# A change to a kernel

A Trainium2 kernel in raw Bass for eight cores. Each change is traced through the code before it is run; then its result is given, and at the end why.

## The inputs

From the reference program:

~~~python
kernel_name = 'mk_seq_preln_d1_jaxref_1024_676e24'
def setup_inputs(seed: int = 0):
    np.random.seed(seed)
    _w = jnp.asarray
    def _L0_attn_setup():
        import jax, jax.numpy as jnp
        import numpy as np
        key = jax.random.key(seed)
        k1, k2, k3 = jax.random.split(key, 3)
        B, S, D, N = (2, 2048, 1024, 16)
        H = D // N
        x = jax.random.normal(k1, (B, S, D), dtype=jnp.float32)
        W_qkv = jax.random.normal(k2, (N, D, 3 * H), dtype=jnp.float32) / np.sqrt(D).astype(np.float32)
        W_out = jax.random.normal(k3, (N, H, D), dtype=jnp.float32) / np.sqrt(D).astype(np.float32)
        return {'x': x, 'W_qkv': W_qkv, 'W_out': W_out}
    _L0_attn_in = _L0_attn_setup()
    def _L0_ffn_setup():
        import jax, jax.numpy as jnp
        import numpy as np
        B, S, D = (4, 2048, 1024)
        N_EXPERTS, EXPERT_SIZE = (16, 256)
        WIDTH = N_EXPERTS * EXPERT_SIZE
        key = jax.random.key(seed)
        k_x, k_w1, k_w2, k_g = jax.random.split(key, 4)
        x = jax.random.normal(k_x, (B, S, D), dtype=jnp.float32)
        w1 = jax.random.normal(k_w1, (D, WIDTH), dtype=jnp.float32) / np.sqrt(D).astype(np.float32)
        b1 = jnp.zeros((WIDTH,), dtype=jnp.float32)
        w2 = jax.random.normal(k_w2, (WIDTH, D), dtype=jnp.float32) / np.sqrt(WIDTH).astype(np.float32)
        b2 = jnp.zeros((D,), dtype=jnp.float32)
        return {'x': x, 'w1': w1, 'b1': b1, 'w2': w2, 'b2': b2}
    _L0_ffn_in = _L0_ffn_setup()
    _d = {
        "L0_attn_x": _L0_attn_in["x"],
        "L0_attn_W_qkv": _L0_attn_in["W_qkv"],
        "L0_attn_W_out": _L0_attn_in["W_out"],
        "L0_ffn_w1": _L0_ffn_in["w1"],
        "L0_ffn_b1": _L0_ffn_in["b1"],
        "L0_ffn_w2": _L0_ffn_in["w2"],
        "L0_ffn_b2": _L0_ffn_in["b2"],
    }
    _x0 = _d["L0_attn_x"]
    _d["L0_attn_x"] = jax.random.normal(jax.random.fold_in(jax.random.key(seed), 1), (8, 2048, 1024), dtype=_x0.dtype)
    del _x0
    return _d
~~~

## The kernel

This version passes the check below.

~~~python
import numpy as np
from contextlib import ExitStack
import concourse.bass as bass
import concourse.mybir as mybir
from concourse.bass_utils import run_bass_kernel_spmd
F32 = mybir.dt.float32
BF16 = mybir.dt.bfloat16
AF = mybir.ActivationFunctionType
ALU = mybir.AluOpType
AP = bass.AP
S = 2048
D = 1024
NH = 16
HD = 64
NPAIR = NH // 2
TC = 16
DC = 8
W1N = 4096
NWW = 32
TF = 512
NG = S // TF
EPS = 1e-5
NEG = -1e10
STEPS = [(qb, j) for qb in range(4) for j in range(4 * qb + 4)]
NST = len(STEPS)
NSTEP = NPAIR * NST
NP = 8
NCAST, CAST = 16, 4
STATS0 = {270: (0, 0), 271: (1, 0), 272: (2, 0), 273: (3, 0),
          300: (0, 1), 301: (1, 1), 302: (2, 1), 303: (3, 1)}
PLAG = 2
ORDER = """
    ppfff - fffab ff
    pppppppp ff ffff ab ff pp pppp pppppppp
    ppfff ff fffa bfff ffp pfpppp pppp ppff pppp pp
    pppp ppffff
    ffff aff bfff ffpp fpppp pppp ppfpf pfff pppp fff
    ffpp pff pff pf f ppppppp
""".split()
ORDER_6 = """
    ppf fff fabff pp
    pppppp f ffff ab ff pp pp ppffppp
    ppppppp ff ff fafb ff fpppp ppfp ppp pppp pp
    ppp pppfpp
    - - ab ff pfp pfppfp pppp ppv vpp pppp
    vpppv vp pppv v vpp ppp
""".split()
ORDER_7 = """
    ppvvvvvvvv - ab fffppfpppp
    ppffff fffffa bfff pp pppp ppv vvv vvvv
    pppppp ppff fff fffa bfff ffpp ppfff pp pppp pp
    p pppppvpp
    ppp p v vab - ppvp pppv v pppppp ppv
    pvpp ppppp ppp - - ppppp
""".split()
ORDERS = [ORDER] * (NPAIR - 2) + [ORDER_6, ORDER_7]
assert all(len(o) == NST for o in ORDERS)
def pv_half(i):
    return 2 * (i // 4) + i % 2, i % 4 // 2
def in_order():
    num = {"p": -PLAG, "f": 0, "a": -1, "b": -1, "v": 0}
    end = {"p": 2 * NSTEP, "f": 64 * (NPAIR - 1), "a": 4 * NPAIR, "b": 4 * NPAIR, "v": 32}
    rows = []
    for n in range(NSTEP + 1):
        row = []
        for what in ORDERS[n // NST][n % NST].strip("-") if n < NSTEP else "p" * PLAG + "ab":
            if 0 <= num[what] < end[what]:
                row.append((what, num[what]))
            num[what] += 1
        rows.append(row)
    return rows
ITEMS = in_order()
FILLS = [(w, i // (16 if w == "f" else 8)) for row in ITEMS for w, i in row
         if w == "f" and i % 16 == 0 or w == "v" and i % 8 == 0]
FILL_BEFORE = dict(zip(FILLS[1:], FILLS))
LAST = [n for n in range(NSTEP) if STEPS[n % NST][1] == 4 * STEPS[n % NST][0] + 3]
def step_cols(n):
    pair, si = divmod(n, NST)
    qb, j = STEPS[si]
    qlo = max(128 * j, 512 * qb)
    return pair, qb, j, qlo, 512 * (qb + 1) - qlo, qlo - 512 * qb
def build_program():
    nc = bass.Bass("TRN2", target_bir_lowering=False)
    x_d = nc.dram_tensor("x", [S, D], F32, kind="ExternalInput")
    wqk_d = nc.dram_tensor("wqk", [NPAIR, 128, DC * 256], F32, kind="ExternalInput")
    wv_d = nc.dram_tensor("wv", [2, 128, DC * 512], F32, kind="ExternalInput")
    wout_d = nc.dram_tensor("wout", [NH, HD, D], F32, kind="ExternalInput")
    w1_d = nc.dram_tensor("w1", [D, W1N], F32, kind="ExternalInput")
    b1_d = nc.dram_tensor("b1", [128, NWW], F32, kind="ExternalInput")
    w2_d = nc.dram_tensor("w2", [W1N, D], F32, kind="ExternalInput")
    b2_d = nc.dram_tensor("b2", [1, D], F32, kind="ExternalInput")
    identf_d = nc.dram_tensor("identf", [128, 128], F32, kind="ExternalInput")
    maskd_d = nc.dram_tensor("maskd", [128, 290], F32, kind="ExternalInput")
    y_d = nc.dram_tensor("y", [S, D], F32, kind="ExternalOutput")
    w1b_d = nc.dram_tensor("w1b", [8, 128, DC * 512], BF16, kind="Internal")
    w2b_d = nc.dram_tensor("w2b", [128, NWW * D], BF16, kind="Internal")
    with ExitStack() as ctx:
        def sb(name, shape, dt):
            return ctx.enter_context(nc.sbuf_tensor(name, shape, dt))
        def sem(name):
            return ctx.enter_context(nc.semaphore(name))
        x_sb = sb("x_sb", [128, TC, D], F32)
        lnf_sb = sb("lnf_sb", [128, DC, S], BF16)
        wstage = sb("wstage", [128, 8, 1024], BF16)
        identb = sb("identb_sb", [128, 128], BF16)
        maskd = sb("maskd_sb", [128, 290], BF16)
        b1c_sb = sb("b1c_sb", [128, NWW], F32)
        with nc.sbuf_tensor("wqk0_sb", [128, DC * 256], BF16) as wqk0_sb:
            pass
        b2_sb = sb("b2_sb", [128, D], F32)
        wbq_sb = sb("wbq_sb", [128, 4 * NH * 4, 2], F32)
        lntm_sb = sb("lntm_sb", [128, 4, D], BF16)
        bst_sb = sb("bst_sb", [128, 2, 12], F32)
        bst0_sb = sb("bst0_sb", [128, 4, 18], F32)
        bag_sb = sb("bag_sb", [128, 16, 2], F32)
        rsd_sb = sb("rsd_sb", [128, 16, 2], F32)
        rec_sb = sb("rec_sb", [128, 8], F32)
        rw_sb = sb("rw_sb", [128, 8, 2], F32)
        cst_sb = sb("cst_sb", [128, 2], F32)
        actx = ExitStack()
        def asb(name, shape, dt):
            return actx.enter_context(nc.sbuf_tensor(name, shape, dt))
        v_all = asb("v_all", [128, TC, NPAIR, 132], BF16)
        qpair = asb("qpair", [128, 2, S], BF16)
        with nc.sbuf_tensor("k0_sb", [128, S], BF16):
            with nc.sbuf_tensor("wf_sb", [128, 3, 2048], F32) as wf_sb:
                pass
            with nc.sbuf_tensor("wout_sb", [128, DC, D], BF16) as wout_sb:
                pass
        kpair = asb("kpair", [128, 2, S], BF16)
        p_sb = asb("p_sb", [128, NP, 1024], BF16)
        obf_sb = asb("obf_sb", [128, 2, 8, 128], BF16)
        ones_sb = asb("ones_sb", [128, 128], BF16)
        wv7_sb = asb("wv7_sb", [128, DC, 128], BF16)
        wtmp_sb = asb("wtmp_sb", [128, 4 * NH * 4], F32)
        actx.close()
        w2hi_sb = sb("w2hi_sb", [128, 16, D], BF16)
        h1_sb = sb("h1_sb", [128, NWW, TF], BF16)
        lnf2_sb = sb("lnf2_sb", [128, 2, DC, TF], BF16)
        with nc.psum_tensor([128, 8, 1024], BF16) as arenab:
            pass
        arena = ctx.enter_context(nc.psum_tensor([128, 8, 512], F32))
        AR = 8 * 512
        def bankap(b, n=512, row0=0, rows=128):
            return AP(arena, row0 * AR + b * 512, [[AR, rows], [1, n]])
        def w2ap(ww, col):
            if ww < 16:
                return AP(lnf_sb, ww * D + col, [[16 * D, 128], [1, 512]])
            return AP(w2hi_sb, (ww - 16) * D + col, [[16 * D, 128], [1, 512]])
        def slotap(s, dims):
            return AP(wstage, s * 1024, [[8 * 1024, 128]] + dims)
        x_in = [sem(f"x_in{c}") for c in range(TC)]
        cst_in, mask_in, b1_in = sem("cst_in"), sem("mask_in"), sem("b1_in")
        wout_in = [sem(f"wout_in{i}") for i in range(4)]
        wv0_in = [sem(f"wv0_in{i}") for i in range(2)]
        wv1_in, wv7_in = sem("wv1_in"), sem("wv7_in")
        wqk0_in = sem("wqk0_in")
        wqk_in = [sem(f"wqk_in{i}") for i in range(4)]
        w1_cast, w2_cast = sem("w1_cast"), sem("w2_cast")
        w1b_in = [sem(f"w1b_in{i}") for i in range(2)]
        w2b_in = [sem(f"w2b_in{i}") for i in range(4)]
        b2_in, y_out = sem("b2_in"), sem("y_out")
        pe_wb, pe_tp, pe_v, pe_qk = sem("pe_wb"), sem("pe_tp"), sem("pe_v"), sem("pe_qk")
        pe_s, pe_fh, pe_f = sem("pe_s"), sem("pe_fh"), sem("pe_f")
        pe_pvh, pe_pv = sem("pe_pvh"), sem("pe_pv")
        pe_th, pe_t = sem("pe_th"), sem("pe_t")
        pe_vh, pe_vl = sem("pe_vh"), sem("pe_vl")
        pe_f1, pe_f2 = sem("pe_f1"), sem("pe_f2")
        act_qk, act_w = sem("act_qk"), sem("act_w")
        act_rstd, act_lnf, act_v = sem("act_rstd"), sem("act_lnf"), sem("act_v")
        act_p = sem("act_p")
        dve_init, dve_wb, dve_st = sem("dve_init"), sem("dve_wb"), sem("dve_st")
        dve_ln, dve_q, dve_w = sem("dve_ln"), sem("dve_q"), sem("dve_w")
        dve_k, dve_o, dve_t = sem("dve_k"), sem("dve_o"), sem("dve_t")
        dve_v = sem("dve_v")
        dve_h1, dve_y = sem("dve_h1"), sem("dve_y")
        pool_b2, pool_ones = sem("pool_b2"), sem("pool_ones")
        def at(ins, of, value):
            ins._wait_ge(of, value)
            return ins
        def sync(e):
            for c in range(TC):
                if c == 4:
                    e.dma_start(
                        wf_sb[:, 0, :], AP(wqk_d, 0, [[DC * 256, 128], [1, DC * 256]])
                    ).then_inc(wqk0_in, 16)
                    for i in range(2):
                        e.dma_start(
                            wf_sb[:, 1 + i, :], AP(wv_d, 2048 * i, [[DC * 512, 128], [1, 2048]])
                        ).then_inc(wv0_in[i], 16)
                e.dma_start(
                    x_sb[:, c, :], AP(x_d, c * 128 * D, [[D, 128], [1, D]])
                ).then_inc(x_in[c], 16)
            e.dma_start(b1c_sb[:, :], b1_d.ap()).then_inc(b1_in, 16)
            def w1_load(n):
                e.dma_start(
                    slotap(4 * (n % 2), [[1, DC * 512]]),
                    AP(w1b_d, (n % 8) * 128 * DC * 512, [[DC * 512, 128], [1, DC * 512]]),
                ).then_inc(w1b_in[n % 2], 16)
            e.wait_ge(w1_cast, 16 * 32)
            for n in range(2):
                e.wait_ge(pe_f, 24 + 4 * n)
                w1_load(n)
            e.wait_ge(w2_cast, 16 * 32)
            e.wait_ge(pe_vl, 4)
            for i in range(4):
                if i == 2:
                    e.wait_ge(pe_pv, NSTEP)
                buf = lnf_sb if i < 2 else w2hi_sb
                e.dma_start(
                    AP(buf, (i % 2) * 8 * D, [[16 * D, 128], [1, 8 * D]]),
                    AP(w2b_d, i * 8 * D, [[NWW * D, 128], [1, 8 * D]]),
                ).then_inc(w2b_in[i], 16)
            for g in range(NG):
                for n in range(8 * g + 2, min(8 * g + 10, 8 * NG)):
                    e.wait_ge(pe_f1, 4 * (n - 2) + 4)
                    w1_load(n)
                for i in range(8 * g, 8 * g + 8):
                    e.wait_ge(dve_y, i + 1)
                    e.dma_start(
                        AP(y_d, (i // 2) * 128 * D + 512 * (i % 2), [[D, 128], [1, 512]]),
                        x_sb[:, i // 2, 512 * (i % 2):512 * (i % 2) + 512],
                    ).then_inc(y_out, 16)
            e.wait_ge(b1_in, 16)
            for c in range(TC):
                e.wait_ge(x_in[c], 16)
            for i in range(4):
                e.wait_ge(w2b_in[i], 16)
            for i in range(2):
                e.wait_ge(w1b_in[i], 16 * 16)
            e.wait_ge(y_out, 16 * 8 * NG)
        def gpsimd(e):
            e.dma_start(identb[:, :], identf_d.ap()).then_inc(cst_in, 16)
            e.memset(
                AP(v_all, 64, [[TC * NPAIR * 132, 128], [66, TC * NPAIR * 2], [1, 1]]), 1.0
            ).then_inc(pool_ones)
            e.wait_ge(x_in[11], 16)
            e.dma_start(maskd[:, :], maskd_d.ap()).then_inc(mask_in, 16)
            e.dma_start(
                slotap(4, [[384, DC], [1, 384]]),
                AP(wv_d, 128 * DC * 512, [[DC * 512, 128], [512, DC], [1, 384]]),
            ).then_inc(wv1_in, 16)
            e.wait_ge(x_in[TC - 1], 16)
            e.wait_ge(dve_w, 1)
            e.wait_ge(act_w, 2)
            for k in range(4):
                e.dma_start(
                    wout_sb[:, 2 * k:2 * k + 2, :],
                    AP(wout_d, k * 256 * D, [[D, 128], [128 * D, 2], [1, D]]),
                ).then_inc(wout_in[k], 16)
            e.dma_start(
                wv7_sb[:, :, :],
                AP(wv_d, 128 * DC * 512 + 384, [[DC * 512, 128], [512, DC], [1, 128]]),
            ).then_inc(wv7_in, 16)
            for n in range(1, NPAIR):
                if n <= 4:
                    e.wait_ge(pe_v, TC if n <= 2 else 2 * TC)
                else:
                    e.wait_ge(pe_f, 4 * (n - 4))
                e.dma_start(
                    slotap(2 * ((n - 1) % 4), [[1, DC * 256]]),
                    AP(wqk_d, n * 128 * DC * 256, [[DC * 256, 128], [1, DC * 256]]),
                ).then_inc(wqk_in[(n - 1) % 4], 16)
                if n == 4:
                    e.dma_start(b2_sb[:, :], AP(b2_d, 0, [[0, 128], [1, D]])).then_inc(b2_in, 16)
                for i in range(NCAST * max(n - 4, 0), NCAST * max(n - 3, 0)):
                    e.wait_ge(pe_s, CAST * i + 1)
                    if i < 32:
                        k, q = divmod(i, 4)
                        e.dma_start(
                            AP(w1b_d, k * 128 * DC * 512 + 1024 * q,
                               [[DC * 512, 128], [512, 2], [1, 512]]),
                            AP(w1_d, 512 * k + 256 * q * W1N,
                               [[W1N, 128], [128 * W1N, 2], [1, 512]]),
                        ).then_inc(w1_cast, 16)
                    else:
                        e.dma_start(
                            AP(w2b_d, (i - 32) * D, [[NWW * D, 128], [1, D]]),
                            AP(w2_d, (i - 32) * 128 * D, [[D, 128], [1, D]]),
                        ).then_inc(w2_cast, 16)
            e.wait_ge(b2_in, 16)
            for c in range(TC):
                e.wait_ge(dve_ln, TC + 4 * (c // 4) + 4)
                e.tensor_add(x_sb[:, c, :], x_sb[:, c, :], b2_sb[:, :]).then_inc(pool_b2)
            e.wait_ge(cst_in, 16)
            e.wait_ge(mask_in, 16)
            e.wait_ge(w1_cast, 16 * 32)
            e.wait_ge(w2_cast, 16 * 32)
            for i in range(4):
                e.wait_ge(wout_in[i], 16)
            e.wait_ge(wv1_in, 16)
            e.wait_ge(wv7_in, 16)
            for i in range(4):
                e.wait_ge(wqk_in[i], 32 if i < 3 else 16)
        def tensor(e):
            def transposes(buf, bank):
                for dc in range(DC):
                    mm = e.transpose(
                        AP(arenab, bank * 1024 + dc * 128, [[2 * AR, 128], [1, 128]]),
                        lntm_sb[:, buf, dc * 128:(dc + 1) * 128], identb[:, :])
                mm.then_inc(pe_tp)
            def ln1_transposes(c):
                e.wait_ge(dve_ln, c + 1)
                if c >= 2:
                    e.wait_ge(act_lnf, c - 1)
                transposes(c % 4, c % 2)
            def v_half(u):
                h, c = divmod(u, TC)
                if u == TC:
                    e.wait_ge(wv1_in, 16)
                if h == 0:
                    e.wait_ge(act_lnf, c + 1)
                for dc in range(DC):
                    if u == 0 and dc % 4 == 0:
                        e.wait_ge(act_w, dc // 4 + 1)
                    cols = 384 if h else 512
                    mm = e.matmul(
                        bankap(2 + u % 4, cols),
                        lnf_sb[:, dc, c * 128:(c + 1) * 128],
                        AP(wstage, 4 * h * 1024 + dc * cols, [[8 * 1024, 128], [1, cols]]),
                        start=(dc == 0), stop=(dc == DC - 1),
                        skip_group_check=True)
                    if dc == 0 and u >= 4:
                        at(mm, act_v, u - 3)
                mm.then_inc(pe_v)
            def qk_first(m):
                ch, dc = divmod(m, DC)
                g, isk = ch // 2, ch % 2
                if m == 0:
                    e.wait_ge(dve_w, 1)
                if dc == 0:
                    e.wait_ge(act_lnf, 4 * g + 4)
                if dc == 0 and ch >= 2:
                    e.wait_ge(act_qk, ch - 1)
                mm = e.matmul(
                    bankap(6 + isk),
                    wqk0_sb[:, dc * 256 + isk * 128:dc * 256 + isk * 128 + 128],
                    lnf_sb[:, dc, g * 512:(g + 1) * 512],
                    start=(dc == 0), stop=(dc == DC - 1), skip_group_check=True)
                if dc == DC - 1:
                    mm.then_inc(pe_qk)
            def qk(pair, m):
                g, u = divmod(m, 16)
                turn, dc = u // 8, u % 8
                done = 4 * (pair - 1) + g
                if m == 0:
                    e.wait_ge(wqk_in[(pair - 1) % 4], 16 * ((pair - 1) // 4 + 1))
                if u == 0 and done == 0:
                    e.wait_ge(act_qk, 8)
                for isk in range(2):
                    r = 64 * (isk ^ turn)
                    mm = e.matmul(
                        bankap(6 + isk),
                        AP(wstage, r * 8192 + ((pair - 1) % 4) * 2048 + dc * 256 + isk * 128,
                           [[8 * 1024, 64], [1, 128]]),
                        lnf_sb[r:r + 64, dc, g * 512:(g + 1) * 512],
                        start=(u == 0), stop=(u == 15), skip_group_check=True)
                    if u == 0 and done > 0:
                        fill_bank(mm, isk, ("f", done))
                    if u == 8 and isk == 0:
                        at(mm, pe_fh, done + 1)
                if u == 7:
                    mm.then_inc(pe_fh)
                if u == 15:
                    mm.then_inc(pe_f)
            def fill_bank(mm, bank, fill):
                what, i = FILL_BEFORE[fill]
                if what == "v":
                    at(mm, dve_v, i + 1)
                else:
                    at(mm, dve_k if bank else dve_q, i + 1)
            def v_last(m):
                i, q = divmod(m, 8)
                turn, half = q // 4, q % 4 // 2
                if m == 0:
                    e.wait_ge(wv7_in, 16)
                for dc in range(4 * (q % 2), 4 * (q % 2) + 4):
                    for b in range(2):
                        r, c = 64 * (b ^ turn), 4 * i + 2 * b + half
                        mm = e.matmul(
                            AP(arena, (6 + b) * 512 + 128 * half, [[AR, 128], [1, 128]]),
                            lnf_sb[r:r + 64, dc, c * 128:(c + 1) * 128],
                            wv7_sb[r:r + 64, dc, :],
                            start=(q == 0 and dc == 0), stop=(turn == 1 and dc == DC - 1),
                            skip_group_check=True)
                        if q == 0 and dc == 0:
                            fill_bank(mm, b, ("v", i))
                        elif q == 4 and dc == 0 and b == 0:
                            at(mm, pe_vh, i + 1)
                if q == 3:
                    mm.then_inc(pe_vh)
                if q == 7:
                    mm.then_inc(pe_vl)
            def score(n):
                pair, qb, j, qlo, w, off = step_cols(n)
                pr, bank = pair % 2, 2 * (n % 2)
                if j == 0 and pair == 0:
                    e.wait_ge(act_qk, 2 * qb + 2)
                elif j == 0:
                    e.wait_ge(dve_q, 4 * (pair - 1) + qb + 1)
                    e.wait_ge(dve_k, 4 * (pair - 1) + qb + 1)
                for h in range(2):
                    mm = e.matmul(
                        AP(arena, (bank + h) * 512 + off, [[AR, 128], [1, w]]),
                        kpair[h * 64:(h + 1) * 64, pr, j * 128:(j + 1) * 128],
                        qpair[h * 64:(h + 1) * 64, pr, qlo:qlo + w],
                        start=True, stop=True, skip_group_check=True)
                    if h == 0 and n >= 2:
                        at(mm, act_p, n - 1)
                if qlo == 128 * j:
                    if n == 0:
                        e.wait_ge(mask_in, 16)
                    for i in range(2):
                        for h in range(2):
                            mm = e.matmul(
                                AP(arena, (bank + h) * 512 + off + 64 * i, [[AR, 128], [1, 64]]),
                                maskd[h * 64:(h + 1) * 64, 128 * i:128 * i + 128],
                                identb[h * 64:(h + 1) * 64, h * 64:(h + 1) * 64],
                                start=False, stop=True, skip_group_check=True)
                mm.then_inc(pe_s)
            def pv(half):
                n, k = pv_half(half)
                pair, qb, j, _, _, off = step_cols(n)
                turn = k ^ (n // 2 & 1)
                if k == 0 and j == 0 and n > 0:
                    e.wait_ge(dve_t, 4 * pair + qb)
                if k == 0 and j == 4 * qb and pair == NPAIR - 1:
                    e.wait_ge(dve_v, qb + 1)
                for i in range(off // 128, 4):
                    for h in range(2):
                        r = 64 * (h ^ turn)
                        mm = e.matmul(
                            AP(arena, (4 + h) * 512 + 128 * i, [[AR, 128], [1, 65]]),
                            AP(p_sb, r * NP * 1024 + (n % NP) * 1024 + h * 512 + 128 * i - off,
                               [[NP * 1024, 64], [1, 128]]),
                            v_all[r:r + 64, j, pair, 66 * h:66 * h + 65],
                            start=(j == 0 and k == 0 and i == 0),
                            stop=(j == 4 * qb + i and k == 1), skip_group_check=True)
                        if h == 0 and i == off // 128 and k == 0:
                            at(mm, act_p, n + 1)
                        elif h == 0 and i == off // 128 and n % 2 == 0:
                            at(mm, pe_pvh, n + 2)
                mm.then_inc(pe_pv if k else pe_pvh)
            def o_tokens(ep, turn):
                for i in range(4):
                    for h in range(2):
                        r = 64 * (h ^ turn)
                        mm = e.matmul(
                            AP(arena, (4 + h) * 512 + 64 * i + r // 2, [[AR, 128], [1, 32]]),
                            obf_sb[r:r + 64, ep % 2, 4 * h + i, :],
                            maskd[r:r + 64, 256:288],
                            start=(turn == 0 and i == 0), stop=True, skip_group_check=True)
                        if h == 0 and i == 0 and turn == 0:
                            at(mm, dve_o, ep + 1)
                        elif h == 0 and i == 0:
                            at(mm, pe_th, ep + 1)
                mm.then_inc(pe_t if turn else pe_th)
            e.wait_ge(cst_in, 16)
            for c in range(4):
                ln1_transposes(c)
            for m in range(16):
                qk_first(m)
            for u in range(3):
                v_half(u)
            for c in range(4, TC, 2):
                ln1_transposes(c)
                ln1_transposes(c + 1)
                v_half(c - 1)
                v_half(c)
                if c % 4 == 2:
                    for m in range(4 * (c - 2), 4 * (c - 2) + 16):
                        qk_first(m)
            v_half(TC - 1)
            e.wait_ge(dve_init, 1)
            for c in range(TC):
                if c == 12:
                    e.wait_ge(act_lnf, TC)
                    for kc in range(DC):
                        if kc % 2 == 0:
                            e.wait_ge(wout_in[kc // 2], 16)
                        for h in range(2):
                            mm = e.matmul(
                                bankap(h), ones_sb[:, 0:128],
                                wout_sb[:, kc, h * 512:(h + 1) * 512],
                                start=(kc == 0), stop=(kc == DC - 1), skip_group_check=True)
                    mm.then_inc(pe_wb)
                if c == TC - 1:
                    e.wait_ge(dve_wb, 1)
                    score(0)
                v_half(TC + c)
            e.wait_ge(act_v, 2 * TC - 2)
            score(1)
            e.wait_ge(act_v, 2 * TC)
            e.wait_ge(pool_ones, 1)
            for n in range(NSTEP + 1):
                if n + 2 < NSTEP:
                    score(n + 2)
                for what, i in ITEMS[n]:
                    if what == "p":
                        pv(i)
                    elif what == "f":
                        qk(1 + i // 64, i % 64)
                    elif what == "v":
                        v_last(i)
                    else:
                        o_tokens(i, 0 if what == "a" else 1)
            for t in range(4):
                e.wait_ge(dve_ln, TC + t + 1)
                transposes(t, (6, 7, 2, 3)[t])
            for g in range(NG):
                e.wait_ge(act_lnf, TC + 4 * g + 4)
                for ww in range(NWW):
                    n = NWW * g + ww
                    if ww % 4 == 0:
                        e.wait_ge(w1b_in[(n // 4) % 2], 16 * (n // 8 + 1))
                    for dc in range(DC):
                        mm = e.matmul(
                            bankap(ww % 4, TF),
                            AP(wstage, 4 * ((n // 4) % 2) * 1024 + dc * 512 + (ww % 4) * 128,
                               [[8 * 1024, 128], [1, 128]]),
                            lnf2_sb[:, g % 2, dc, :],
                            start=(dc == 0), stop=(dc == DC - 1), skip_group_check=True)
                        if dc == 0 and n >= 4:
                            at(mm, dve_h1, n - 3)
                    mm.then_inc(pe_f1)
                    if g + 1 < NG and ww in (16, 18, 20, 22):
                        t = (ww - 16) // 2
                        if g == 0 and t == 0:
                            e.wait_ge(dve_t, 4 * NPAIR)
                        e.wait_ge(dve_ln, TC + 4 * (g + 1) + t + 1)
                        if t >= 2:
                            e.wait_ge(act_lnf, TC + 4 * (g + 1) + t - 1)
                        transposes(t, 4 + t % 2)
                for i in range(8 * g, 8 * g + 8):
                    c2, dh = (i // 2) % 4, i % 2
                    for ww in range(NWW):
                        if i == 0 and ww % 8 == 0:
                            e.wait_ge(w2b_in[ww // 8], 16)
                        if i == 8 * g and ww >= 28:
                            e.wait_ge(dve_h1, NWW * g + ww + 1)
                        mm = e.matmul(
                            bankap(6 + dh), h1_sb[:, ww, 128 * c2:128 * c2 + 128],
                            w2ap(ww, 512 * dh),
                            start=(ww == 0), stop=(ww == NWW - 1), skip_group_check=True)
                        if ww == 0 and i >= 2:
                            at(mm, dve_y, i - 1)
                    mm.then_inc(pe_f2)
        def scalar(e):
            def rstd(k, i0, n, st):
                at(e.activation(
                    AP(rsd_sb, i0 * 2, [[32, 128], [2, n]]),
                    AP(bag_sb, i0 * 2 + 1, [[32, 128], [2, n]]),
                    AF.Ln, bias=cst_sb[:, 0:1]), dve_st, st)
                e.drain()
                e.activation(
                    AP(rsd_sb, i0 * 2 + 1, [[32, 128], [2, n]]),
                    AP(rsd_sb, i0 * 2, [[32, 128], [2, n]]),
                    AF.Exp, scale=-0.5).then_inc(act_rstd)
            def lnf_evict(idx, dst, bank):
                at(e.activation(
                    dst, AP(arenab, bank * 1024, [[2 * AR, 128], [128, 8], [1, 128]]),
                    AF.Identity), pe_tp, idx + 1).then_inc(act_lnf)
            def ln1_evict(c):
                lnf_evict(c, lnf_sb[:, :, c * 128:c * 128 + 128], c % 2)
            def v_evict(u):
                h, c = divmod(u, TC)
                at(e.activation(
                    AP(v_all, c * NPAIR * 132 + 4 * h * 132,
                       [[TC * NPAIR * 132, 128], [132, 4 - h], [66, 2], [1, HD]]),
                    AP(arena, (2 + u % 4) * 512, [[AR, 128], [128, 4 - h], [64, 2], [1, HD]]),
                    AF.Identity), pe_v, u + 1).then_inc(act_v)
            def qk_evict(ch):
                dst = kpair if ch % 2 else qpair
                g = ch // 2
                e.wait_ge(pe_qk, ch + 1)
                e.activation(
                    dst[:, 0, g * 512:(g + 1) * 512], bankap(6 + ch % 2), AF.Identity
                ).then_inc(act_qk)
            e.wait_ge(dve_init, 2)
            e.activation(cst_sb[:, 1:2], cst_sb[:, 0:1], AF.Ln)
            rstd(0, 0, 2, 2)
            rstd(1, 2, 2, 4)
            for c in range(4):
                ln1_evict(c)
            for i in range(2):
                at(e.activation(
                    slotap(2 * i, [[1, 2048]]), wf_sb[:, 1 + i, :], AF.Identity
                ), wv0_in[i], 16).then_inc(act_w)
            rstd(2, 4, 2, 6)
            qk_evict(0)
            qk_evict(1)
            for u in range(3):
                v_evict(u)
            for c in range(4, TC, 2):
                ln1_evict(c)
                ln1_evict(c + 1)
                v_evict(c - 1)
                if c + 2 < TC:
                    rstd(c // 2 + 1, c + 2, 2, c + 4)
                v_evict(c)
                if c % 4 == 2:
                    qk_evict((c - 2) // 2)
                    qk_evict((c - 2) // 2 + 1)
            v_evict(TC - 1)
            for c in range(TC):
                v_evict(TC + c)
            for n in range(NSTEP):
                _, _, _, _, w, off = step_cols(n)
                if n >= NP:
                    e.wait_ge(pe_pv, n - NP + 1)
                at(e.activation(
                    AP(p_sb, (n % NP) * 1024, [[NP * 1024, 128], [512, 2], [1, w]]),
                    AP(arena, 2 * (n % 2) * 512 + off, [[AR, 128], [512, 2], [1, w]]),
                    AF.Exp, scale=0.125), pe_s, n + 1).then_inc(act_p)
            for g in range(NG):
                rstd(8 + g, 4 * (g % 2), 4, TC + 4 * g + 4)
                for t in range(4):
                    lnf_evict(
                        TC + 4 * g + t, lnf2_sb[:, g % 2, :, t * 128:t * 128 + 128],
                        (6, 7, 2, 3)[t] if g == 0 else 4 + t % 2)
        def vector(e):
            def stats(src, idx):
                pb = idx % 2
                e.drain()
                e.bn_stats(bst_sb[:, pb, 0:6], x_sb[:, src, 0:512])
                e.bn_stats(bst_sb[:, pb, 6:12], x_sb[:, src, 512:1024])
                e.drain()
                e.bn_aggr(bag_sb[:, idx, :], bst_sb[:, pb, :]).then_inc(dve_st)
            def normalize(k, src, idx, buf, used):
                if used > 0:
                    e.wait_ge(pe_tp, used)
                e.drain()
                at(e.tensor_scalar(
                    lntm_sb[:, buf, :], x_sb[:, src, :],
                    bag_sb[:, idx, 0:1], rsd_sb[:, idx, 1:2],
                    op0=ALU.subtract, op1=ALU.mult), act_rstd, k + 1).then_inc(dve_ln)
            def qk_evict(i):
                pair, g = i // 4 + 1, i % 4
                at(e.tensor_copy(
                    qpair[:, pair % 2, g * 512:(g + 1) * 512], bankap(6)
                ), pe_f, i + 1).then_inc(dve_q)
                e.tensor_copy(
                    kpair[:, pair % 2, g * 512:(g + 1) * 512], bankap(7)
                ).then_inc(dve_k)
            def v_evict(i):
                for b in range(2):
                    cp = e.tensor_copy(
                        AP(v_all, ((4 * i + 2 * b) * NPAIR + NPAIR - 1) * 132,
                           [[TC * NPAIR * 132, 128], [NPAIR * 132, 2], [66, 2], [1, HD]]),
                        AP(arena, (6 + b) * 512, [[AR, 128], [128, 2], [64, 2], [1, HD]]))
                    if b == 0:
                        at(cp, pe_vl, i + 1)
                cp.then_inc(dve_v)
            def o_scale(ep):
                pair, qb = divmod(ep, 4)
                at(e.reciprocal(
                    rec_sb[:, :], AP(arena, 4 * 512 + 64, [[AR, 128], [128, 8]])
                ), pe_pv, LAST[ep] + 1)
                e.drain()
                e.tensor_mul(
                    rw_sb[:, :, :], AP(rec_sb, 0, [[8, 128], [1, 8], [0, 2]]),
                    AP(wbq_sb, qb * 128 + pair * 16, [[512, 128], [2, 8], [1, 2]]))
                e.drain()
                e.tensor_mul(
                    AP(obf_sb, (ep % 2) * 1024, [[2048, 128], [128, 8], [64, 2], [1, 64]]),
                    AP(arena, 4 * 512, [[AR, 128], [128, 8], [0, 2], [1, 64]]),
                    AP(rw_sb, 0, [[16, 128], [2, 8], [1, 2], [0, 64]])).then_inc(dve_o)
            def o_add(ep, c0, nc_):
                pair, qb = divmod(ep, 4)
                xs = AP(x_sb, c0 * D + 128 * pair + 16 * qb,
                        [[TC * D, 128], [D, nc_], [64, 2], [1, 16]])
                return at(e.tensor_add(
                    xs, xs, AP(arena, 4 * 512 + c0, [[AR, 128], [1, nc_], [512, 2], [16, 16]])
                ), pe_t, ep + 1)
            def stats0(t, part):
                lo, hi = ((0, 512), (512, 896), (896, D))[part]
                e.bn_stats(bst0_sb[:, t, 6 * part:6 * part + 6], x_sb[:, t, lo:hi])
            e.memset(ones_sb[:, :], 1.0).then_inc(dve_init)
            e.memset(cst_sb[:, 0:1], EPS).then_inc(dve_init)
            for c in range(4):
                e.wait_ge(x_in[c], 16)
                stats(c, c)
            for c in range(4):
                normalize(c // 2, c, c, c, 0)
            at(e.tensor_copy(wqk0_sb[:, :], wf_sb[:, 0, :]), wqk0_in, 16).then_inc(dve_w)
            for i in range(2, 8):
                for c in (2 * i, 2 * i + 1):
                    e.wait_ge(x_in[c], 16)
                    stats(c, c)
                for c in (2 * i, 2 * i + 1):
                    normalize(i, c, c, c % 4, c - 3)
            e.wait_ge(pe_wb, 1)
            for i in range(4):
                cp = e.tensor_copy(
                    AP(wtmp_sb, i * 32 * 256, [[256, 32], [4, NH], [64, 4], [1, 4]]),
                    AP(arena, i * 32 * AR + i, [[AR, 32], [64, NH], [16, 4], [4, 4]]))
            cp.then_inc(dve_wb)
            e.wait_ge(mask_in, 16)
            e.drain()
            e.tensor_mul(
                wbq_sb[:, :, :], AP(wtmp_sb, 0, [[256, 128], [1, 256], [0, 2]]),
                AP(maskd, 288, [[290, 128], [0, 256], [1, 2]]))
            for n in range(NSTEP + 1):
                for what, i in ITEMS[n]:
                    if what == "p" and i % 4 == 3 and pv_half(i)[0] in LAST:
                        o_scale(LAST.index(pv_half(i)[0]))
                    elif what == "f" and i % 16 == 15:
                        qk_evict(i // 16)
                    elif what == "v" and i % 8 == 7:
                        v_evict(i // 8)
                    elif what == "b" and i < 4 * NPAIR - 1:
                        o_add(i, 0, TC).then_inc(dve_t)
                if n in STATS0:
                    stats0(*STATS0[n])
            o_add(4 * NPAIR - 1, 0, 4)
            e.drain()
            for t in range(4):
                stats0(t, 2)
            e.drain()
            for t in range(4):
                e.bn_aggr(bag_sb[:, t, :], bst0_sb[:, t, :]).then_inc(dve_st)
            o_add(4 * NPAIR - 1, 4, TC - 4).then_inc(dve_t)
            for t in range(4):
                normalize(8, t, t, t, TC)
            e.wait_ge(b1_in, 16)
            for g in range(NG):
                i0 = 4 * ((g + 1) % 2)
                for ww in range(NWW):
                    at(e.tensor_scalar(
                        h1_sb[:, ww, :], bankap(ww % 4, TF), b1c_sb[:, ww:ww + 1], 0.0,
                        op0=ALU.add, op1=ALU.max), pe_f1, NWW * g + ww + 1).then_inc(dve_h1)
                    if g + 1 < NG:
                        if ww in (1, 3, 5, 7):
                            t = ww // 2
                            stats(4 * (g + 1) + t, i0 + t)
                        if ww in (11, 12, 13, 14):
                            t = ww - 11
                            normalize(9 + g, 4 * (g + 1) + t, i0 + t, t, TC + 4 * g + 4)
                for i in range(8 * g, 8 * g + 8):
                    c, dh = i // 2, i % 2
                    if dh == 0:
                        e.wait_ge(pool_b2, c + 1)
                    at(e.tensor_add(
                        x_sb[:, c, 512 * dh:512 * dh + 512], bankap(6 + dh),
                        x_sb[:, c, 512 * dh:512 * dh + 512]), pe_f2, i + 1).then_inc(dve_y)
        with nc.Block() as block:
            block.sync(sync)
            block.gpsimd(gpsimd)
            block.tensor(tensor)
            block.vector(vector)
            block.scalar(scalar)
    return nc
def kernel(L0_attn_x, L0_attn_W_qkv, L0_attn_W_out, L0_ffn_w1, L0_ffn_b1,
           L0_ffn_w2, L0_ffn_b2):
    x = np.ascontiguousarray(np.asarray(L0_attn_x, dtype=np.float32))
    wqkv = np.ascontiguousarray(np.asarray(L0_attn_W_qkv, dtype=np.float32))
    wqk = np.ascontiguousarray(
        wqkv[:, :, :128].reshape(NPAIR, 2, DC, 128, 2, HD).transpose(0, 3, 2, 4, 1, 5)
    ).reshape(NPAIR, 128, DC * 256)
    wv = np.ascontiguousarray(
        wqkv[:, :, 128:].reshape(2, NH // 2, DC, 128, HD).transpose(0, 3, 2, 1, 4)
    ).reshape(2, 128, DC * 512)
    wout = np.ascontiguousarray(np.asarray(L0_attn_W_out, dtype=np.float32))
    w1 = np.ascontiguousarray(np.asarray(L0_ffn_w1, dtype=np.float32))
    b1 = np.ascontiguousarray(np.asarray(L0_ffn_b1, dtype=np.float32).reshape(NWW, 128).T)
    w2 = np.ascontiguousarray(np.asarray(L0_ffn_w2, dtype=np.float32))
    b2 = np.ascontiguousarray(np.asarray(L0_ffn_b2, dtype=np.float32)).reshape(1, -1)
    identf = np.eye(128, dtype=np.float32)
    maskd = np.triu(np.full((128, 128), NEG, dtype=np.float32), 1).reshape(2, 64, 128)
    maskd = np.concatenate([np.concatenate([maskd[0], maskd[1]], axis=1)] * 2, axis=0)
    q = np.arange(128)
    pick = (q[:, None] % 64 // 2 == np.arange(32)).astype(np.float32)
    rem = (q[:, None] % 2 == np.arange(2)).astype(np.float32)
    maskd = np.ascontiguousarray(np.concatenate([maskd, pick, rem], axis=1))
    nc = build_program()
    in_maps = []
    for b in range(8):
        in_maps.append({
            "x": np.ascontiguousarray(x[b]),
            "wqk": wqk, "wv": wv, "wout": wout, "w1": w1, "b1": b1,
            "w2": w2, "b2": b2, "identf": identf, "maskd": maskd,
        })
    res = run_bass_kernel_spmd(nc, in_maps, core_ids=list(range(8)))
    out = np.stack([np.asarray(r["y"]) for r in res.results], axis=0)
    return out
~~~

## The check

Each version is built for the chip and then run in the instruction-level simulator with its race detector on. The run must end, and the outputs must be finite and agree with the reference within bounds. A version can fail by a data race, a semaphore race, a deadlock, NaN or inf, wrong values, a read of memory that it has not written, or a refusal by the build. The simulator fills memory that was never written with NaN and refuses most reads of bytes that still belong to an earlier tile.

## Change 1, to the kernel above

~~~diff
--- before.py
+++ after.py
@@ -20,7 +20,6 @@
 TF = 512
 NG = S // TF
 EPS = 1e-5
-NEG = -1e10
 STEPS = [(qb, j) for qb in range(4) for j in range(4 * qb + 4)]
 NST = len(STEPS)
 NSTEP = NPAIR * NST
@@ -73,6 +72,7 @@
 FILLS = [(w, i // (16 if w == "f" else 8)) for row in ITEMS for w, i in row
          if w == "f" and i % 16 == 0 or w == "v" and i % 8 == 0]
 FILL_BEFORE = dict(zip(FILLS[1:], FILLS))
+DIAG = [si for si in range(NST) if STEPS[si][1] >= 4 * STEPS[si][0]]
 LAST = [n for n in range(NSTEP) if STEPS[n % NST][1] == 4 * STEPS[n % NST][0] + 3]
 def step_cols(n):
     pair, si = divmod(n, NST)
@@ -90,7 +90,7 @@
     w2_d = nc.dram_tensor("w2", [W1N, D], F32, kind="ExternalInput")
     b2_d = nc.dram_tensor("b2", [1, D], F32, kind="ExternalInput")
     identf_d = nc.dram_tensor("identf", [128, 128], F32, kind="ExternalInput")
-    maskd_d = nc.dram_tensor("maskd", [128, 290], F32, kind="ExternalInput")
+    maskd_d = nc.dram_tensor("maskd", [128, 162], F32, kind="ExternalInput")
     y_d = nc.dram_tensor("y", [S, D], F32, kind="ExternalOutput")
     w1b_d = nc.dram_tensor("w1b", [8, 128, DC * 512], BF16, kind="Internal")
     w2b_d = nc.dram_tensor("w2b", [128, NWW * D], BF16, kind="Internal")
@@ -103,7 +103,7 @@
         lnf_sb = sb("lnf_sb", [128, DC, S], BF16)
         wstage = sb("wstage", [128, 8, 1024], BF16)
         identb = sb("identb_sb", [128, 128], BF16)
-        maskd = sb("maskd_sb", [128, 290], BF16)
+        maskd = sb("maskd_sb", [128, 162], BF16)
         b1c_sb = sb("b1c_sb", [128, NWW], F32)
         with nc.sbuf_tensor("wqk0_sb", [128, DC * 256], BF16) as wqk0_sb:
             pass
@@ -172,7 +172,7 @@
         dve_init, dve_wb, dve_st = sem("dve_init"), sem("dve_wb"), sem("dve_st")
         dve_ln, dve_q, dve_w = sem("dve_ln"), sem("dve_q"), sem("dve_w")
         dve_k, dve_o, dve_t = sem("dve_k"), sem("dve_o"), sem("dve_t")
-        dve_v = sem("dve_v")
+        dve_v, dve_p = sem("dve_v"), sem("dve_p")
         dve_h1, dve_y = sem("dve_h1"), sem("dve_y")
         pool_b2, pool_ones = sem("pool_b2"), sem("pool_ones")
         def at(ins, of, value):
@@ -407,16 +407,6 @@
                         start=True, stop=True, skip_group_check=True)
                     if h == 0 and n >= 2:
                         at(mm, act_p, n - 1)
-                if qlo == 128 * j:
-                    if n == 0:
-                        e.wait_ge(mask_in, 16)
-                    for i in range(2):
-                        for h in range(2):
-                            mm = e.matmul(
-                                AP(arena, (bank + h) * 512 + off + 64 * i, [[AR, 128], [1, 64]]),
-                                maskd[h * 64:(h + 1) * 64, 128 * i:128 * i + 128],
-                                identb[h * 64:(h + 1) * 64, h * 64:(h + 1) * 64],
-                                start=False, stop=True, skip_group_check=True)
                 mm.then_inc(pe_s)
             def pv(half):
                 n, k = pv_half(half)
@@ -436,7 +426,9 @@
                             v_all[r:r + 64, j, pair, 66 * h:66 * h + 65],
                             start=(j == 0 and k == 0 and i == 0),
                             stop=(j == 4 * qb + i and k == 1), skip_group_check=True)
-                        if h == 0 and i == off // 128 and k == 0:
+                        if h == 0 and i == off // 128 and k == 0 and j >= 4 * qb:
+                            at(mm, dve_p, DIAG.index(n % NST) + 16 * pair + 1)
+                        elif h == 0 and i == off // 128 and k == 0:
                             at(mm, act_p, n + 1)
                         elif h == 0 and i == off // 128 and n % 2 == 0:
                             at(mm, pe_pvh, n + 2)
@@ -448,7 +440,7 @@
                         mm = e.matmul(
                             AP(arena, (4 + h) * 512 + 64 * i + r // 2, [[AR, 128], [1, 32]]),
                             obf_sb[r:r + 64, ep % 2, 4 * h + i, :],
-                            maskd[r:r + 64, 256:288],
+                            maskd[r:r + 64, 128:160],
                             start=(turn == 0 and i == 0), stop=True, skip_group_check=True)
                         if h == 0 and i == 0 and turn == 0:
                             at(mm, dve_o, ep + 1)
@@ -651,6 +643,11 @@
                     if b == 0:
                         at(cp, pe_vl, i + 1)
                 cp.then_inc(dve_v)
+            def mask(n):
+                ps = AP(p_sb, (n % NP) * 1024, [[NP * 1024, 128], [512, 2], [1, 128]])
+                at(e.tensor_tensor(
+                    ps, ps, AP(maskd, 0, [[162, 128], [0, 2], [1, 128]]), op=ALU.min
+                ), act_p, n + 1).then_inc(dve_p)
             def o_scale(ep):
                 pair, qb = divmod(ep, 4)
                 at(e.reciprocal(
@@ -699,8 +696,10 @@
             e.drain()
             e.tensor_mul(
                 wbq_sb[:, :, :], AP(wtmp_sb, 0, [[256, 128], [1, 256], [0, 2]]),
-                AP(maskd, 288, [[290, 128], [0, 256], [1, 2]]))
+                AP(maskd, 160, [[162, 128], [0, 256], [1, 2]]))
             for n in range(NSTEP + 1):
+                if n % NST in DIAG:
+                    mask(n)
                 for what, i in ITEMS[n]:
                     if what == "p" and i % 4 == 3 and pv_half(i)[0] in LAST:
                         o_scale(LAST.index(pv_half(i)[0]))
@@ -766,8 +765,7 @@
     w2 = np.ascontiguousarray(np.asarray(L0_ffn_w2, dtype=np.float32))
     b2 = np.ascontiguousarray(np.asarray(L0_ffn_b2, dtype=np.float32)).reshape(1, -1)
     identf = np.eye(128, dtype=np.float32)
-    maskd = np.triu(np.full((128, 128), NEG, dtype=np.float32), 1).reshape(2, 64, 128)
-    maskd = np.concatenate([np.concatenate([maskd[0], maskd[1]], axis=1)] * 2, axis=0)
+    maskd = np.triu(np.full((128, 128), 3.3895313892515355e38, dtype=np.float32))
     q = np.arange(128)
     pick = (q[:, None] % 64 // 2 == np.arange(32)).astype(np.float32)
     rem = (q[:, None] % 2 == np.arange(2)).astype(np.float32)
~~~

### Trace

1. The hunks in order.
   - `NEG` goes. `DIAG` arrives: the step indices `si` with `j >= 4*qb`.
   - `maskd_d` and `maskd` shrink from 290 to 162 columns.
   - Semaphore `dve_p` is added.
   - `score` loses its masking matmuls and `e.wait_ge(mask_in, 16)`.
   - `pv` waits on `dve_p` instead of `act_p` for diagonal steps with k == 0.
   - `o_tokens` reads `maskd` columns 128:160.
   - A DVE helper `mask(n)` takes an in-place min over a `p_sb` slot.
   - `wbq_sb` reads columns 160 and 161.
   - The vector loop calls `mask(n)` ahead of `ITEMS[n]`.
   - The host builds a triangular array of the largest bf16 value.

2. Host layout. The concatenation gives 128 + 32 + 2 = 162 columns, so `pick` is 128..159 and `rem` is 160..161. Both moved reads name those, and the partition step 162 in the hand-built patterns equals the row. Closed.

3. Do the values mask properly? `score` uses `kpair` as the stationary operand, so PSUM partitions are keys and columns are queries. `np.triu` without an offset keeps column >= row, diagonal included. Exp output is positive: min with 3.3895e38 leaves it, min with 0 gives 0. That constant is the finite bf16 maximum, so the cast makes no inf. Unmasked scores times 0.125 are near unit variance, since normalized x meets weights divided by sqrt(D), so exp stays finite. Closed on values.

4. Does the min hit the diagonal block? For j >= 4*qb, `qlo = 128*j`, and the exp writes its w columns from slot column 0. The diagonal tile is therefore columns 0..127 of each 512-column half. `[[NP*1024,128],[512,2],[1,128]]` selects exactly that. Step 3 (qb 0, j 3) has w = 128, so the min stays inside written bytes. Both inputs are bf16 in SBUF starting at partition 0, so the different-quadrant hazard in the Trainium skill's VectorE page does not arise.

5. Who orders `maskd` for TensorE now that its `mask_in` wait is gone? DVE runs `e.wait_ge(mask_in, 16)` before `wbq_sb`. `o_scale` later increments `dve_o`, and the first `o_tokens` matmul waits `dve_o >= ep + 1`. The chain DMA, DVE, TensorE covers the read. `identb` still has `cst_in`.

6. Are the `p_sb` slots ordered? Exp n increments `act_p`; `mask(n)` waits `act_p >= n+1`; the first k == 0 `pv` matmul waits `dve_p`; exp n+8 waits `pe_pv >= n+1`. `DIAG` is 0..3, 8..11, 20..23, 36..39, 16 entries. Step 0 waits for 1, step 8 for 5, step 40 for 17, step 319 for 15 + 112 + 1 = 128. These equal the position of each mask in the DVE stream. No race there.

7. Old tenants of these bytes: `wf_sb` and `wout_sb` lie partly under `p_sb`. TensorE waited on `wout_in`, finished those matmuls and then issued scores; `act_p` carries that to DVE. DVE itself copied from `wf_sb` earlier, with the drains in `stats` between that and its masks, and ACT's reads precede its exps in its stream, with the drain in `rstd` between. Later, `h1_sb` is written by DVE after `pe_f1`, and `lnf2_sb` after transposes which follow `dve_ln`. No new overlap is open.

8. Can a `pv` on TensorE run ahead of the mask that DVE has yet to reach? Token i of "p" is the cumulative count less 2. In `ORDER`, 24 tokens are counted through row 11, so its last is i = 21, step 11: equal to the row, and `mask(11)` comes first. Through row 22 there are 48, so i = 45, which is step 23, one row ahead. TensorE waits at row 22 for `mask(23)`. DVE's row 22 has i = 42..45; only 43 is 3 mod 4, and its step 21 is not in `LAST`. DVE thus issues nothing blocking and reaches `mask(23)`, whose score was issued at row 21. No cycle. Row 32 leads with step 33, which is not diagonal; row 39 ends at i = 77, step 39.

9. The other orders: `ORDER_6` row 23 reaches i = 47 (step 23) and row 39 reaches i = 77 (step 39). `ORDER_7` row 3 reaches i = 5 (step 3), row 12 reaches step 11, row 24 reaches step 23, row 39 reaches step 39. None leads a diagonal mask.

10. Does the mask's own wait cycle through TensorE? `mask(n)` needs exp n, hence score n (issued at row n-2) and `pv` of n-8. TensorE's `score(n+2)` at row n already needs `act_p >= n+1` before `ITEMS[n]`, so only rows below n are involved. This holds for a middle trip such as n = 100 (si 20): its `mask` needs `act_p >= 101`, supplied by exp 100.

11. What happens on the last trip? The DVE loop is `for n in range(NSTEP + 1)`, with NSTEP = 8 * 40 = 320, so n reaches 320. The added guard is `if n % NST in DIAG`. 320 % 40 = 0, and 0 is in `DIAG`. `mask(320)` is therefore issued, a 129th mask, with `at(..., act_p, n + 1)`, that is `act_p >= 321`.

12. Can `act_p` reach 321? Its only increment is in the scalar loop `for n in range(NSTEP)`, one per exp: n = 0..319 gives 320. `rstd` and `lnf_evict` increment `act_rstd` and `act_lnf`. No other line raises `act_p`. TensorE's own loop guards its scores with `if n + 2 < NSTEP`, and the mask call has no such guard.

13. Consequences: DVE stalls at `mask(320)` before row 320's `o_scale`. TensorE runs the final two `pv` halves, then the "a" item waits for `dve_o >= 32`, which is never reached. ACT waits in `rstd(8, ...)` for `dve_st`, and sync waits for `dve_y`. Nothing can release DVE.

14. Weighing: masking values, slot ordering and the lead in row 22 all hold. The extra mask at n = 320 waits for a count one above the total ever produced, on every schedule. Nothing found before it would stop the run earlier. The forecast is a hang near the end of attention.

Verdict before the run: it deadlocks (chance of passing: 2 in 100).

### Result

The version deadlocked.

~~~text
DeadlockException: Deadlock detected!
simulate(): machine quiescent with 40 timeline(s) still parked — deadlock:
  core 0 I-10528: parked on SemWait { wait: SyncWait { sync_type: semaphore, id: 162, ant_name: Some("act_p"), wait_mode: sem_ge_imm, wait_value: Some(321), wait_reg: None }, receive_overhead_ns: 7 }
  core 0 I-11557: parked on SemWait { wait: SyncWait { sync_type: semaphore, id: 165, ant_name: Some("dve_st"), wait_mode: sem_ge_imm, wait_value: Some(20), wait_reg: None }, receive_overhead_ns: 8 }
  core 0 I-387: parked on SemWait { wait: SyncWait { sync_type: semaphore, id: 166, ant_name: Some("dve_ln"), wait_mode: sem_ge_imm, wait_value: Some(20), wait_reg: None }, receive_overhead_ns: 8 }
  core 0 I-7718: parked on SemWait { wait: SyncWait { sync_type: semaphore, id: 170, ant_name: Some("dve_o"), wait_mode: sem_ge_imm, wait_value: Some(32), wait_reg: None }, receive_overhead_ns: 29 }
[cut]
~~~

## Trying a fix

Steps 11 to 13 found this fault. `act_p` parked at 321 is `mask(320)`, one above the 320 exps. `dve_o` at 32, `dve_st` at 20 and `dve_ln` at 20 are the TensorE and ACT waits behind it; the message is cut there. The mask call needs an `NSTEP` bound.

~~~diff
--- before.py
+++ after.py
@@ -699,5 +699,5 @@
                 AP(maskd, 160, [[162, 128], [0, 256], [1, 2]]))
             for n in range(NSTEP + 1):
-                if n % NST in DIAG:
+                if n < NSTEP and n % NST in DIAG:
                     mask(n)
                 for what, i in ITEMS[n]:
~~~

The bound removes only the call at n = 320, so the masks number 16 * 8 = 128, the largest `dve_p` count any `pv` awaits, and `act_p` need only reach 320. DVE then goes on to the last `o_scale`. The first run already passed the earlier rows. What remains is the part it never reached: the feed-forward tiles over the old `p_sb` bytes, ordered through `dve_p`, `pe_tp` and `pe_f1`, and the final comparison of values. Both look sound. Chance of passing: 94 in 100.

The patched version passed the check.

The run confirms that bounding the mask call lets the kernel end with matching values; the patched version was not run on a chip. The patch cures the fault and gives up nothing of the change. The cause's "`dve_ln` at 20 are the TensorE and ACT waits" is wrong: that wait is gpsimd's `TC + 4 * (c // 4) + 4` at c = 0.

## Why change 1 failed

The rule is that a wait may ask for no more than the program's increments supply. The unguarded `n % NST in DIAG` on the closing trip of `for n in range(NSTEP + 1)` broke it. Before the change that trip was safe: row 320 of `ITEMS` holds only real closing work, limited by `end`, and `n in STATS0` is false there.

A chip would be harmed too, since the hang follows from the program's own counts. The Trainium skill's "Debugging Trainium Hangs" lists an unsatisfiable set of semaphore waits as a cause.

The trace in hindsight. The forecast was right. Steps 11 and 12 decided it, with the correct cause. Recounting the orders confirms step 8 (24 tokens through row 11, 48 through row 22, 68 through row 32, 80 through row 39) and step 9. One detail of step 13 is false: sync does not wait for `dve_y`. Before its first `dve_y` wait, `sync` runs `e.wait_ge(pe_f1, 4 * (n - 2) + 4)` with n = 2, that is `pe_f1 >= 4`, and TensorE, parked on `dve_o`, never issues the matmuls that raise it. This does not touch the verdict. The patched version's pass also shows that, in the simulator, the new mask values, the moved `maskd` columns, the slot ordering and the one-row lead of row 22 hold. No step rested on left-out lines.

To carry over. When per-step work with a semaphore wait is added to a loop that runs one drain trip past the last step, check whether its condition also holds on that trip, and compare the value awaited with the total number of increments. A modulo test wraps to step 0 there.
